# A change to a kernel

A Trainium2 kernel in raw Bass. Each change is traced through the code before it is run; then its result is given, and at the end why.

## The inputs

From the reference program:

~~~python
kernel_name = 'mk_recurrent_d1_jaxref_r8_8d5eb6'
~~~

The reference program's inputs, by name, type and shape:

~~~text
L0_attn_hidden_states: float32 [2, 1024, 512]
L0_attn_W_in: float32 [2048, 512]
L0_attn_conv_w: float32 [1024, 4]
L0_attn_conv_b: float32 [1024]
L0_attn_W_x: float32 [64, 1024]
L0_attn_W_dt: float32 [1024, 32]
L0_attn_b_dt: float32 [1024]
L0_attn_A_log: float32 [1024, 16]
L0_attn_D: float32 [1024]
L0_attn_W_out: float32 [512, 1024]
L0_ffn_gate_w: float32 [512, 8]
L0_ffn_expert_w: float32 [8, 512, 512]
~~~

## The kernel

This version passes the check below. Parts that the changes do not touch are left out, as marked.

~~~python
from contextlib import ExitStack
import concourse.bass as bass
from concourse import mybir
F32 = mybir.dt.float32
I32 = mybir.dt.int32
ALU = mybir.AluOpType
ACT = mybir.ActivationFunctionType
AX_X = mybir.AxisListType.X
P = 128
BATCH, SEQ, H = 2, 1024, 512
D_IN, N, K, R, E = 1024, 16, 4, 32, 8
TOK = BATCH * SEQ
TC = 512
NCH = TOK // TC
PER_ROW = SEQ // TC
NT = D_IN // P
HK = H // P
TT = TC // P
NG = 4
NQ = N // NG
CH = P // NG
NR = P // CH
UNITS = NR * NQ
# ... lines 24 to 28 left out
QUADS = NQ * TILES
RING = 4
REP = 16 * NR
RT = SEQ // P
SLOTS = 2 * RT + E - 1
ROWS = SLOTS * P
# ... lines 35 to 41 stand in the diff
    return SLOT_STEPS.get(NT * (c % PER_ROW) + t, (None, None))
def early_x(c, t):
# ... lines 44 to 48 left out
def on_pool(m):
    return m % NQ in POOL_QUADS.get(m // NQ % (PER_ROW * NT), ())
def dve_pairs(m):
    return m - pool_pairs(m)
def kept_states(m):
    c, rest = divmod(m, NQ * NT)
    kept = 2 * NQ * NT * ((c + 1) // 2)
    return kept + (2 * rest if c % PER_ROW < PER_ROW - 1 else 0)
def scan_moe(nc, x, wx_in, wg_in, wdt_in, wxp, wring, gate_w, means, a_log, conv_w, conv_b, d_skip,
             token_ids, route_consts, bc_dram, rep_rows, xn_rows, xnT_rows, order, slot_rows, s_rows, out):
    with ExitStack() as ctx:
# ... lines 60 to 63 left out
        def sem(name):
            return ctx.enter_context(nc.semaphore(name))
        xnT = sb("xnT", 2, HK, TC)
        w_out = sb("w_out", NT, H)
        drive = sb("drive", RING, NR, TC)
        rep = sb("rep", 2, NR, 2, TC)
# ... lines 70 to 80 left out
        b_all, c_all = sb("b_all", NQ, TC), sb("c_all", NQ, TC)
# ... lines 82 to 93 left out
        a_neg = sb("a_neg", NT * UNITS)
        cw, cb, dsk = sb("cw", NT * K), sb("cb", NT), sb("dsk", NT)
        ident = sb("ident", P)
# ... lines 97 to 104 left out
        ident_i, stats, mv = spare[0][:, 0:P], spare[1][:, 0:96], spare[1][:, 96:128]
        stats, mv = stats.rearrange("p (k f) -> p k f", f=6), mv.rearrange("p (k f) -> p k f", f=2)
        nv, nl, nr, nt_, m1 = (spare[1][:, 128 + 16 * k:144 + 16 * k] for k in range(5))
        logit, rank, cmp_ = (spare[2][:, 128 * k:128 * (k + 1)].rearrange("p (t e) -> p t e", e=E) for k in range(3))
        first, both, pos = (spare[0][:, 128 * k:128 * (k + 1)].rearrange("p (t e) -> p t e", e=E) for k in (1, 2, 3))
# ... lines 110 to 113 left out
        before, ones, slot_no = consts[:, 0:P], consts[:, P:2 * P], consts[:, 2 * P:2 * P + SLOTS]
        r1, r2, e1, e2, e_no = (spare[3][:, lo:lo + n] for lo, n in ((288, 16), (304, 16), (320, 16), (336, 16), (352, BATCH * SLOTS)))
        logit_T, past = res, res[:, 0:BATCH * SLOTS * E].rearrange("p (b j e) -> p b j e", j=SLOTS, e=E)
        x_in = rep[:, :, :, :, :].rearrange("p a r k t -> p (a r k) t")
        x_w = drive[:, 0:2, :, :].rearrange("p s r t -> p (s r) t")
        later_xnT = xy[:, 1, :, :].rearrange("p (c k) t -> p c k t", k=HK)
        second = [x_slot[:, :], xT_slot[:, :, :].rearrange("p k m -> p (k m)"), y_slot[:, :], res[:, :]]
        sc = ps("sc_ps", NR, TC)
        y_ps, x_ps, dt_ps, f_ps = ps("y_ps", TC), ps("x_ps", TC), ps("dt_ps", TC), ps("f_ps", TC)
        def x_bank(j):
            return (x_ps[:, :], sc[:, 2, :], sc[:, 3, :])[j % 3] if j < NT else x_ps[:, :]
        def padded(j):
            if j >= NT or j % 3 == 0:
                return x_pad[:, :]
            return drive[:, 1 + j % 3, 0:2, :].rearrange("p r t -> p (r t)")[:, 0:TC + K - 1]
        def out_bank(c, i):
            if c < NCH - 1:
                return x_ps[:, :] if i % 2 == 0 else f_ps[:, :]
            return (x_ps[:, :], dt_ps[:, :], f_ps[:, :], sc[:, 0, :])[i]
        def gate_bank(c, t):
            return x_ps if t == NT - 1 and c < NCH - 1 else dt_ps
        def residual(c, i):
            return w_ring[:, 1, i, :] if c < NCH - 1 else b_all[:, i, :]
        def xn_part(c, h):
# ... lines 138 to 143 stand in the diff
        s_wdt = sem("s_wdt")
        s_dtu = sem("s_dtu")
        s_wr = [sem(f"s_wr{s}") for s in range(2)]
# ... lines 147 to 153 stand in the diff
        s_res = [sem(f"s_res{c}") for c in range(NCH)]
        s_out = [sem(f"s_out{i}") for i in range(TT)]
        id_zero, id_ok = sem("id_zero"), sem("id_ok")
        stack_ok = sem("stack_ok")
        a_exp, a_ok = sem("a_exp"), sem("a_ok")
        dve_link, act_link = sem("dve_link"), sem("act_link")
# ... lines 160 to 162 left out
        lgT_mm, lgT_ok, lg_mm = sem("lgT_mm"), sem("lgT_ok"), sem("lg_mm")
        lg_d, lg_e = sem("lg_d"), sem("lg_e")
        pick_ok, pos_mm = sem("pick_ok"), sem("pos_mm")
        slot_ok, prob_ok = sem("slot_ok"), sem("prob_ok")
        tok_zero = sem("tok_zero")
        s_zero, s_xn = sem("s_zero"), sem("s_xn")
        s_scat, s_list = [sem(f"s_scat{b}") for b in range(BATCH)], sem("s_list")
# ... lines 170 to 184 left out
        decay_ok, drive_ok, scan_ok = sem("decay_ok"), sem("drive_ok"), sem("scan_ok")
# ... lines 186 to 192 left out
        x_t = x.rearrange("(n p) h -> n p h", p=P)
# ... lines 194 to 196 left out
        def column(t, q, r):
            return t * UNITS + q * NR + r
        def low_done(eng, m):
            if on_pool(m):
                eng.wait_ge(pool_ok, pool_pairs(m + 1))
# ... lines 202 to 216 stand in the diff
                             (cw[:, :], conv_w), (cb[:, :], conv_b), (dsk[:, :], d_skip),
                             (mean_w[0:SSM, :], means), (tok_ids[:, :], token_ids),
                             (consts[:, :], route_consts)):
                sp.dma_start(dst, src).then_inc(s_const, 16)
            for g in range(1, NCH):
                for i in range(TT):
                    sp.dma_start(x_in[:, g * TT + i, :], x_t[g * TT + i]).then_inc(s_x[g], 16)
# ... lines 224 to 235 left out
            for b in range(BATCH):
                sp.dma_start(order[b].rearrange("(p j) o -> p (j o)", p=P),
                             slot_tok[:, SLOTS * b:SLOTS * (b + 1)]).then_inc(s_zero, 16)
            for k in range(16):
                sp.wait_ge(xn_ok, k + 1)
                sp.dma_start(xn_rows[P * k:P * (k + 1), :], x_in[:, k, :]).then_inc(s_xn, 16)
# ... lines 242 to 244 left out
            def load_order(b):
                sp.wait_ge(s_scat[b], 16 * 2 * RT)
# ... lines 247 to 249 left out
            def load_expert(b, j):
# ... lines 251 to 254 left out
                row = sp.value_load(e_row[0:1, SLOTS * b + j:SLOTS * b + j + 1], min_val=0, max_val=P * (E - 1))
# ... lines 256 to 260 left out
            def spread(k):
                sp.wait_ge(s_dtu, 16 * (k + 1))
                if k >= 2:
                    sp.wait_ge(decay_ok, UNITS * (k - 1))
                    drives_done(sp, NQ * (k - 1))
# ... lines 266 to 272 stand in the diff
            def spread_rows(c, q, k, dst, done):
                rows = bc_dram[c, k:k + N, :].rearrange("(o g q) t -> q o g t", o=1, q=NQ)[q]
                sp.dma_start(dst[:, q, :], rows.broadcast_to([CH, NG, TC])).then_inc(done[q], 16)
            def spread_b(c, q):
                if q == 0:
                    sp.wait_ge(s_bc0, 16 * (c + 1))
                if c:
                    drives_done(sp, NQ * (NT * c - 1) + q + 1)
                spread_rows(c, q, 0, b_all, s_b)
            def spread_c(c, q):
                if c:
                    m = NQ * (NT * c - 1) + q
# ... lines 285 to 296 left out
            def load_residual(c):
                rows = x[TC * c:TC * (c + 1), :].rearrange("(i p) h -> p i h", p=P)
                if c == NCH - 1:
                    drives_done(sp, QUADS)
                    sp.dma_start(b_all[:, :, :], rows).then_inc(s_res[c], 16)
# ... lines 302 to 304 left out
                sp.dma_start(w_ring[:, 1, :, :], rows).then_inc(s_res[c], 16)
# ... lines 306 to 313 left out
            for n in range(TILES):
# ... lines 315 to 317 left out
                if n == 3:
                    for half in range(2):
                        sp.dma_start(w_out[:, HK * half:HK * (half + 1), :], wring[E + half]).then_inc(s_wo, 16)
# ... lines 321 to 371 left out
        def _(pool):
            pool.memset(ident_i[:, :], 0.0).then_inc(id_zero, 1)
            pool.wait_ge(id_zero, 1)
            pool.affine_select(out=ident[:, :], in_=ident_i[:, :], compare_op=ALU.not_equal, fill=1.0, base=0,
                               pattern=[[-1, P]], channel_multiplier=1).then_inc(id_ok, 1)
            pool.memset(slot_tok[:, :], 0).then_inc(tok_zero, 1)
            def put_in_order(b, lo, hi):
                for k in range(RT * b + lo, RT * b + hi):
                    for row in (row1, row2):
# ... lines 381 to 388 stand in the diff
            def gather_slot(b, j):
                if j is None:
# ... lines 391 to 400 left out
            def gather_pairs(c, lo, hi):
                b = c // PER_ROW
                if lo == 0:
# ... lines 404 to 406 left out
                for i in range(lo, hi):
# ... lines 408 to 413 left out
            def drives(m):
# ... lines 415 to 424 left out
                pool.tensor_tensor(drive[:, m % RING, :, :], rep[:, n % 2, :, 1, :],
                                   b_all[:, q:q + 1, :].broadcast_to([P, NR, TC]), ALU.mult).then_inc(drive_ok, 1)
            def low_products(m):
# ... lines 428 to 431 left out
                pool.wait_ge(scan_ok, NR * m + 2)
# ... lines 433 to 436 left out
                pool.tensor_tensor(drive[:, m % RING, 0:2, :], drive[:, m % RING, 0:2, :],
                                   c_all[:, q:q + 1, :].broadcast_to([P, 2, TC]), ALU.mult).then_inc(pool_ok, 1)
# ... lines 439 to 445 left out
            for n in range(TILES):
# ... lines 447 to 450 left out
                added = c - 1 if (c and even and t == 1) or (not even and t == NT - 1) else None
                drives(NQ * n + 2)
# ... lines 453 to 468 stand in the diff
                put_in_order(*puts_at(n, 2))
                if added is not None:
# ... lines 471 to 473 left out
                drives(NQ * n + 5)
                low_products(NQ * n + 3)
# ... lines 476 to 485 left out
                add_residual(NCH - 1, i)
        @block.scalar
# ... lines 488 to 494 stand in the diff
                ins.then_inc(act_link, 1)
                act.wait_ge(act_link, links[0])
            def copy_transposed(tiles):
                for k in tiles:
                    act.wait_ge(tr_mm, k + 1)
                    c, j = divmod(k, TT)
                    to = xnT[:, c, :, :] if c < 2 else later_xnT[:, c - 2, :, :]
                    act.copy(to[:, :, P * j:P * (j + 1)],
                             sc[:, k % 2, :].rearrange("p (k t) -> p k t", k=HK)).then_inc(tr_ev, 1)
            def copy_x(j):
                c, t = divmod(j, NT)
                kept = j - 2 if j < NT else j
                if kept > 0:
                    act.wait_ge(conv_ok, kept)
                    act.wait_ge(halo_ok, kept)
                pad = halo[:, t, :] if c % PER_ROW else no_halo[:, :]
                act.activation(padded(j)[:, 0:K - 1], pad, ACT.Copy).then_inc(pad_ok, 1)
                act.wait_ge(x_mm, j + 1)
                act.copy(padded(j)[:, K - 1:], x_bank(j)).then_inc(x_ev, 1)
                act.wait_ge(pad_ok, j + 1)
                act.wait_ge(x_ev, j + 1)
                act.activation(x_bank(j), padded(j)[:, 0:TC], ACT.Identity, scale=cw[:, t * K:t * K + 1],
                               bias=cb[:, t:t + 1]).then_inc(tap_ok, 1)
                act.activation(halo[:, t, :], padded(j)[:, TC:TC + K - 1], ACT.Copy).then_inc(halo_ok, 1)
            def silu_x(j):
                c, t = divmod(j, NT)
                act.wait_ge(conv_ok, j + 1)
                act.activation(xy[:, c % 2, t, :], xy[:, c % 2, t, :], ACT.Silu).then_inc(x_ok, 1)
            act.wait_ge(ln_v, 1)
            link(act.activation(nl[:, 0:TT], nv[:, 0:TT], ACT.Ln))
            act.activation(nr[:, 0:TT], nl[:, 0:TT], ACT.Exp, scale=-0.5).then_inc(ln_r, 1)
            act.wait_ge(s_const, 16 * 9)
            act.activation(a_neg[:, :], a_neg[:, :], ACT.Exp).then_inc(a_exp, 1)
            copy_transposed(range(TT))
            copy_x(0)
            copy_x(1)
            act.wait_ge(ln_v, 2)
            link(act.activation(nl[:, TT:], nv[:, TT:], ACT.Ln))
            act.activation(nr[:, TT:], nl[:, TT:], ACT.Exp, scale=-0.5).then_inc(ln_r, 1)
            act.preload_act_table_set(SILU)
# ... lines 535 to 544 stand in the diff
                if k:
                    act.wait_ge(dt_ok, k)
                act.activation(t_e[:, :], dt_ps[:, :], ACT.Abs).then_inc(abs_ok, 1)
                act.wait_ge(abs_ok, k + 1)
                act.activation(t_e[:, :], t_e[:, :], ACT.Exp, scale=-1.0).then_inc(exp_ok, 1)
# ... lines 550 to 552 left out
            def keep_dt(k):
# ... lines 554 to 556 left out
                act.copy(dt, dt_ps[:, :]).then_inc(dt_cp, 1)
            def keep_states(m, h):
                n, q = divmod(m, NQ)
# ... lines 560 to 562 left out
                lo = column(t, q, 2 * h)
                if h == 0 and on_pool(m):
                    last = drive[:, m % RING, 0:2, TC - 1]
                else:
                    last = sc[:, 2 * h:2 * h + 2, TC - 1]
                act.activation(state[:, lo:lo + 2], last, ACT.Copy).then_inc(state_ok, 1)
            def decays(m, h):
                n, q = divmod(m, NQ)
                if n >= TILES:
                    return
                t = n % NT
                if m:
                    if h:
                        act.wait_ge(high_ok, m)
                    elif on_pool(m - 1):
                        act.wait_ge(scan_ok, NR * (m - 1) + 2)
                    else:
                        act.wait_ge(low_ok, dve_pairs(m))
# ... lines 581 to 588 stand in the diff
                                   scale=a_neg[:, lo:lo + 1]).then_inc(decay_ok, 1)
            def copy_slot_T(b, j):
# ... lines 591 to 598 left out
                act.copy(xT_slot[:, :, :], f_ps[:, :].rearrange("p (k t) -> p k t", k=HK)).then_inc(xt_ev, 1)
            def copy_slot_y(b, j):
# ... lines 601 to 608 left out
                act.copy(y_slot[:, :], f_ps[:, :]).then_inc(f_ev, 1)
# ... lines 610 to 615 left out
            def copy_out(c, i):
# ... lines 617 to 619 left out
                act.copy(moe[:, i, :], x_ps[:, :]).then_inc(s_ev, 1)
# ... lines 621 to 630 left out
            def diagonal(n):
                if n:
                    act.wait_ge(skip_mm, n)
                act.activation(diag[:, :], ident[:, :], ACT.Copy, scale=dsk[:, n % NT:n % NT + 1]).then_inc(diag_ok, 1)
# ... lines 635 to 647 left out
            def silu_moe(c, lo, hi):
                act.wait_ge(comb_ok, TT * c + hi)
                act.activation(moe[:, lo:hi, :], moe[:, lo:hi, :], ACT.Silu).then_inc(moe_ok, hi - lo)
# ... lines 651 to 655 left out
            def rms_root(c):
                act.wait_ge(mean_mm, c + 1)
                link(act.activation(t_w[0:SSM, :], x_ps[0:SSM, :], ACT.Ln, bias=eps[0:SSM, 0:1]))
                act.activation(t_w[0:SSM, :], t_w[0:SSM, :], ACT.Exp, scale=-0.5).then_inc(ssm_r, 1)
# ... lines 660 to 673 stand in the diff
                b, even = c // PER_ROW, c % PER_ROW == 0
                first_slot, second_slot = slots_at(c, t)
                left_slot = slots_at((n - 1) // NT, (n - 1) % NT)[1] if n else None
# ... lines 677 to 683 stand in the diff
                    keep_dt(n + 1)
                copy_slot_y(b, left_slot)
# ... lines 686 to 693 left out
                decays(m + 1, 0)
                if early is not None:
                    copy_x(NT * (c + 1) + early)
                decays(m + 1, 1)
# ... lines 698 to 702 left out
                decays(m + 2, 0)
# ... lines 704 to 730 left out
                elif n + 2 < TILES:
                    softplus(n + 2)
                decays(m + 4, 0)
# ... lines 734 to 738 left out
        def _(dve):
            links = [0]
            def link(ins):
                links[0] += 1
                ins.then_inc(dve_link, 1)
                dve.wait_ge(dve_link, links[0])
            def newton(v, r, t):
                link(dve.tensor_tensor(t, v, r, ALU.mult))
                link(dve.tensor_tensor(t, t, r, ALU.mult))
                link(dve.tensor_scalar(t, t, -0.5, 1.5, ALU.mult, ALU.add))
                link(dve.tensor_tensor(r, r, t, ALU.mult))
            dve.memset(dt_in[:, :], 1.0).then_inc(dve_link, 1)
# ... lines 751 to 764 stand in the diff
                dve.wait_ge(dve_link, links[0])
                dve.tensor_scalar(nv[:, lo:hi], mv[:, lo:hi, 1], LN_EPS, None, ALU.add).then_inc(ln_v, 1)
            def normalise(tiles):
                for k in tiles:
                    dve.tensor_scalar(x_in[:, k, :], x_in[:, k, :], mv[:, k, 0:1], nr[:, k:k + 1],
                                      ALU.subtract, ALU.mult).then_inc(xn_ok, 1)
# ... lines 771 to 777 stand in the diff
            link(dve.tensor_reduce(stack[:, :], ident[:, :].rearrange("p (c g) -> p c g", g=NG), AX_X, ALU.add))
# ... lines 779 to 785 stand in the diff
                    dve.wait_ge(lg_mm, 1)
                    link(dve.tensor_copy(logit[:, :, :].rearrange(per_chunk, j=TT),
                                         sc[:, 3, :].rearrange("p (j c f) -> p c j f", c=NCH, f=CH)[:, :, :, 0:E]))
                    link(dve.tensor_reduce(m1, logit[:, :, :], AX_X, ALU.max))
                    link(dve.memset(rank[:, :, :], 0.0))
                for e in range(lo, hi):
                    if e:
                        dve.tensor_tensor(cmp_[:, :, 0:e], logit[:, :, e:e + 1].broadcast_to([P, 16, e]),
                                          logit[:, :, 0:e], ALU.is_gt).then_inc(dve_link, 1)
                        links[0] += 1
                    dve.tensor_tensor(cmp_[:, :, e:E], logit[:, :, e:e + 1].broadcast_to([P, 16, E - e]),
                                      logit[:, :, e:E], ALU.is_ge).then_inc(dve_link, 1)
                    links[0] += 1
                    dve.wait_ge(dve_link, links[0])
                    link(dve.tensor_tensor(rank[:, :, :], rank[:, :, :], cmp_[:, :, :], ALU.add))
                if hi < E:
                    return
                link(dve.tensor_tensor(logit[:, :, :], logit[:, :, :],
                                       m1.rearrange("p (t o) -> p t o", o=1).broadcast_to([P, 16, E]),
                                       ALU.subtract))
                dve.sem_inc(lg_d, 1)
                link(dve.tensor_scalar(first[:, :, :], rank[:, :, :], 1.0, None, ALU.is_le))
                link(dve.tensor_scalar(both[:, :, :], rank[:, :, :], 2.0, None, ALU.is_le))
# ... lines 809 to 816 stand in the diff
                    link(dve.tensor_tensor(ah[:, :, j, :], ah[:, :, j - 1, :], in_tile[:, :, j - 1, :], ALU.add))
                link(dve.tensor_tensor(count[:, :, :], ah[:, :, RT - 1, :], in_tile[:, :, RT - 1, :], ALU.add))
                link(dve.tensor_scalar(tiles[:, :, :], count[:, :, :], 0.0, None, ALU.is_gt))
                for j in range(1, RT):
# ... lines 821 to 823 left out
                for e in range(1, E):
                    link(dve.tensor_tensor(tile0[:, :, e], tile0[:, :, e - 1], tiles[:, :, e - 1], ALU.add))
                link(dve.tensor_tensor(tile1[:, :, :], tile0[:, :, :], tiles[:, :, :], ALU.add))
                link(dve.tensor_tensor(pos[:, :, :], ahead[:, :, :], earlier, ALU.add))
                for b in range(BATCH):
                    link(dve.scalar_tensor_tensor(out=pos[:, RT * b:RT * (b + 1), :],
                                                  in0=tile0[:, b:b + 1, :].broadcast_to([P, RT, E]), scalar=float(P),
                                                  in1=pos[:, RT * b:RT * (b + 1), :], op0=ALU.mult, op1=ALU.add))
                link(dve.tensor_tensor(both[:, :, :], both[:, :, :], first[:, :, :], ALU.subtract))
                for pick, r, row in ((first, r1, row1), (both, r2, row2)):
                    link(dve.tensor_tensor(sel[:, :, :], pick[:, :, :], pos[:, :, :], ALU.mult))
                    link(dve.tensor_reduce(r, sel[:, :, :], AX_X, ALU.add))
                    link(dve.tensor_copy(row[:, :], r))
                for b in range(BATCH):
                    link(dve.tensor_tensor(past[:, b, :, :], tile1[:, b:b + 1, :].broadcast_to([P, SLOTS, E]),
# ... lines 839 to 843 left out
                dve.sem_inc(slot_ok, 1)
            def route_weights():
                dve.wait_ge(lg_e, 1)
                for pick, e_sum in ((first, e1), (both, e2)):
                    link(dve.tensor_tensor(sel[:, :, :], pick[:, :, :], logit[:, :, :], ALU.mult))
                    link(dve.tensor_reduce(e_sum, sel[:, :, :], AX_X, ALU.add))
                link(dve.tensor_tensor(r1, e1, e2, ALU.add))
                link(dve.reciprocal(r1, r1))
                link(dve.tensor_tensor(p1[:, :], e1, r1, ALU.mult))
                dve.tensor_tensor(p2[:, :], e2, r1, ALU.mult).then_inc(prob_ok, 1)
            def convolve(j):
                c, t = divmod(j, NT)
                dve.wait_ge(tap_ok, j + 1)
                if c == 1:
                    dve.wait_ge(s_stage, 16 * (NCH - 2))
                    dve.wait_ge(lgT_mm, 1)
                if c >= 2:
                    dve.wait_ge(o_mm, TT * (c - 1))
                for k in range(1, K):
                    tap = dve.scalar_tensor_tensor(out=x_bank(j) if k < K - 1 else xy[:, c % 2, t, :], in0=padded(j)[:, k:k + TC],
                                                   scalar=cw[:, t * K + k:t * K + k + 1], in1=x_bank(j),
                                                   op0=ALU.mult, op1=ALU.add)
                    if k < K - 1:
# ... lines 867 to 880 stand in the diff
                dve.wait_ge(ln_ok, k + 1)
                link(dve.scalar_tensor_tensor(out=dt_ps[:, :], in0=dt_ps[:, :], scalar=0.0, in1=t_e[:, :],
                                              op0=ALU.max, op1=ALU.add))
                link(dve.scalar_tensor_tensor(out=dt_ps[:, :], in0=t_w[:, :], scalar=-1.0, in1=dt_ps[:, :],
                                              op0=ALU.add, op1=ALU.subtract))
                dve.tensor_tensor(dt_ps[:, :], t_l[:, :], dt_ps[:, :], ALU.subtract).then_inc(sp_ok, 1)
                dve.wait_ge(sp_ok, k + 1)
                dve.wait_ge(x_ok, k + 1)
                if k:
                    dve.wait_ge(s_dtu, 16 * k)
                dve.tensor_tensor(u, dt_ps[:, :], xy[:, c % 2, t, :], ALU.mult).then_inc(dt_ok, 1)
# ... lines 892 to 898 stand in the diff
                    dve.wait_ge(state_ok, kept_states(m - NQ * NT) + h + 1)
                for r in (2 * h, 2 * h + 1):
                    lo = column(t, q, r)
                    to = drive[:, m % RING, r, :] if h == 0 and on_pool(m) else sc[:, r, :]
                    dve.wait_ge(decay_ok, NR * m + r + 1)
                    dve.tensor_tensor_scan(to, sc[:, r, :], drive[:, m % RING, r, :],
                                           state[:, lo:lo + 1] if follows else 0.0,
                                           ALU.mult, ALU.add).then_inc(scan_ok, 1)
            def products(m, h):
                n, q = divmod(m, NQ)
                c, t = divmod(n, NT)
                dve.wait_ge(scan_ok, NR * m + 2 * h + 2)
                if t == 0:
                    dve.wait_ge(s_c[q], 16 * (c + 1))
                dve.tensor_tensor(drive[:, m % RING, 2 * h:2 * h + 2, :], sc[:, 2 * h:2 * h + 2, :],
                                  c_all[:, q:q + 1, :].broadcast_to([P, 2, TC]),
                                  ALU.mult).then_inc(high_ok if h else low_ok, 1)
            def low(m):
                scans(m, 0)
                if not on_pool(m):
                    products(m, 0)
            def high(m):
                scans(m, 1)
                products(m, 1)
            def gate_tile(n):
                c, t = divmod(n, NT)
                dve.wait_ge(sum_ok, NQ * (n + 1))
                dve.wait_ge(g_ok, n + 1)
                dve.tensor_tensor(xy[:, c % 2, t, :], y_ps[:, :], gate[:, :], ALU.mult).then_inc(gated, 1)
            def combine(c):
                for i in range(TT):
                    k = TT * c + i
                    dve.wait_ge(scaled, k + 1)
                    dve.scalar_tensor_tensor(out=moe[:, i, :], in0=second[i], scalar=p2[:, k:k + 1], in1=moe[:, i, :],
                                             op0=ALU.mult, op1=ALU.add).then_inc(comb_ok, 1)
            def out_tile(c, i):
# ... lines 935 to 940 left out
                dve.tensor_tensor(moe[:, i, :], s_part, moe[:, i, :], ALU.mult).then_inc(o_mul, 1)
            def rms(c):
                dve.wait_ge(ssm_r, c + 1)
                r, mean, tmp = t_w[0:SSM, :], x_ps[0:SSM, :], t_l[0:SSM, :]
                link(dve.scalar_tensor_tensor(out=mean, in0=mean, scalar=RMS_EPS, in1=r, op0=ALU.add, op1=ALU.mult))
                link(dve.tensor_tensor(mean, mean, r, ALU.mult))
                link(dve.scalar_tensor_tensor(out=tmp, in0=mean, scalar=-3.0, in1=r, op0=ALU.add, op1=ALU.mult))
                if c:
                    dve.wait_ge(s_bc0, 16 * c)
# ... lines 950 to 966 stand in the diff
                early, late = early_x(c, t), late_x(c, t)
                chunk_end = t == NT - 1 and c < NCH - 1
# ... lines 969 to 978 stand in the diff
                    step_sizes(n + 1)
                low(m + 1)
                if early is not None:
                    convolve(NT * (c + 1) + early)
                if after_odd and t == 2:
                    out_tile(c - 1, 3)
                high(m + 1)
                low(m + 2)
                if after_odd and t == 1:
                    out_tile(c - 1, 0)
                high(m + 2)
                if late is not None:
                    convolve(NT * (c + 1) + late)
# ... lines 992 to 996 left out
                low(m + 3)
# ... lines 998 to 1014 left out
        def _(pe):
            pe.wait_ge(id_ok, 1)
            def transposes(tiles):
                for k in tiles:
                    pe.wait_ge(xn_ok, k + 1)
                    if k >= 2:
                        pe.wait_ge(tr_ev, k - 1)
                    for h in range(HK):
                        last = pe.transpose(sc[:, k % 2, P * h:P * (h + 1)], x_in[:, k, P * h:P * (h + 1)],
                                            ident[:, :])
                    last.then_inc(tr_mm, 1)
            def router_logits():
                for h in range(HK):
                    for c in range(NCH):
                        last = pe.matmul(f_ps[CH * c:CH * (c + 1), :], w_gate[:, h, :],
                                         xn_part(c, h), start=(h == 0), stop=(h == HK - 1))
                last.then_inc(lgT_mm, 1)
            def turn_logits():
                pe.wait_ge(lgT_ok, 1)
                for j in range(TT):
                    last = pe.transpose(sc[:, 3, P * j:P * (j + 1)], logit_T[:, P * j:P * (j + 1)], ident[:, :])
                last.then_inc(lg_mm, 1)
# ... lines 1037 to 1043 stand in the diff
                c, t = divmod(j, NT)
                for h in range(HK):
                    last = pe.matmul(x_bank(j), w(h), xnT[:, c % 2, h, :],
                                     start=(h == 0), stop=(h == HK - 1))
                last.then_inc(x_mm, 1)
            def next_x(j):
# ... lines 1050 to 1052 left out
                if t == 0:
# ... lines 1054 to 1058 left out
                    elif c >= 2:
                        pe.wait_ge(o_mul, TT * (c - 1))
                project_x(j, lambda h: w_x[:, h, :])
            def add_ssm(c, t):
                pe.wait_ge(x_ok, NT * c + t + 1)
                mm = pe.matmul(dt_ps[0:SSM, :], w_ssm[:, t, :], xy[:, c % 2, t, :], start=(t == 0), stop=(t == NT - 1))
                if t == NT - 1:
                    mm.then_inc(ssm_mm, 1)
            def means_of(c):
                pe.wait_ge(sq_ok, c + 1)
                pe.wait_ge(x_ok, NT * (c + 1))
                pe.matmul(x_ps[0:SSM, :], mean_w[0:SSM, :], t_e[0:SSM, :], start=True, stop=True).then_inc(mean_mm, 1)
            def step_sizes(k):
                c, t = divmod(k, NT)
                if t == 0:
                    pe.wait_ge(dtin_ok, c + 1)
                if k:
                    pe.wait_ge(dt_ok, k)
                    pe.wait_ge(dt_cp, k)
                if k >= 2:
                    pe.wait_ge(g_ok, k - 1)
                pe.wait_ge(s_wdt, 16)
                pe.matmul(dt_ps[:, :], w_dt[:, t, :], dt_in[:, :], start=True, stop=True).then_inc(dt_mm, 1)
# ... lines 1082 to 1095 left out
            def turn_slot(b, j):
# ... lines 1097 to 1104 left out
                for h in range(HK):
                    last = pe.transpose(f_ps[:, P * h:P * (h + 1)], x_slot[:, P * h:P * (h + 1)], ident[:, :])
                last.then_inc(xt_mm, 1)
            def expert(b, j):
# ... lines 1109 to 1114 left out
                for h in range(HK):
                    last = pe.matmul(f_ps[:, :], xT_slot[:, h, :], w_ring[:, j % 2, h, :],
                                     start=(h == 0), stop=(h == HK - 1))
                last.then_inc(f_mm, 1)
            def skip(n):
# ... lines 1120 to 1123 left out
                pe.matmul(y_ps[:, :], diag[:, :], xy[:, c % 2, t, :], start=True, stop=False).then_inc(skip_mm, 1)
            def sums(m):
                low_done(pe, m)
                pe.wait_ge(high_ok, m + 1)
                for r in range(NR):
                    last = pe.matmul(y_ps[CH * r:CH * (r + 1), :], stack[:, :], drive[:, m % RING, r, :],
                                     start=False, stop=(m % NQ == NQ - 1))
                last.then_inc(sum_ok, 1)
            def out_tile(c, i, lo=0, hi=NT):
# ... lines 1133 to 1135 left out
                pe.wait_ge(gated, NT * c + hi)
# ... lines 1137 to 1148 left out
                elif lo == 0:
                    if i == 0:
                        pe.wait_ge(s_ev, TT * (b + 1))
                    elif i == 1:
                        pe.wait_ge(g_ok, TILES)
                    elif i == 2:
# ... lines 1155 to 1158 left out
                for t in range(lo, hi):
                    last = pe.matmul(bank, xy[:, c % 2, t, P * i:P * (i + 1)], w_out[:, t, :],
                                     start=(t == 0), stop=(t == NT - 1))
                if hi == NT:
                    last.then_inc(o_mm, 1)
            transposes(range(TT))
            pe.wait_ge(s_const, 16 * 9)
            pe.wait_ge(s_xw, 16)
            pe.wait_ge(tr_ev, TT)
            for t in range(NT):
                if t >= 3:
# ... lines 1170 to 1187 stand in the diff
                m = NQ * n
                b, even = c // PER_ROW, c % PER_ROW == 0
# ... lines 1190 to 1193 left out
                if chunk_end:
                    step_sizes(n + 1)
# ... lines 1196 to 1253 left out
    for lo, count in ((0, R), (R, N), (R + N, N)):
# ... lines 1255 to 1293 left out
~~~

## The check

Each version is built for the chip and then run in the instruction-level simulator with its race detector on. The run must end, and the outputs must be finite and agree with the reference within bounds. A version can fail by a data race, a semaphore race, a deadlock, NaN or inf, wrong values, a read of memory that it has not written, or a refusal by the build. The simulator fills memory that was never written with NaN and refuses most reads of bytes that still belong to an earlier tile.

## Change 1, to the kernel above

~~~diff
--- before.py
+++ after.py
@@ -35,7 +35,6 @@
 POOL_QUADS = {k: (0, 1, 2) if 1 < k < 14 else () for k in range(16)}
 SLOT_STEPS = {2: (None, 0), 3: (1, 2), 4: (3, 4), 5: (5, 6), 6: (7, 8), 7: (9, 10),
               8: (11, 12), 9: (13, 14), 10: (15, 16), 11: (17, 18), 12: (19, 20), 13: (21, 22)}
-TURNS = {2: range(4, 6), 3: range(6, 8), 4: range(8, 10), 5: range(10, 12), 6: range(12, 14), 7: range(14, 16)}
 EARLY_X = {3: 1, 4: 3, 5: 5, 6: 7}
 LATE_X = {2: 0, 3: 2, 4: 4, 5: 6}
 def slots_at(c, t):
@@ -138,6 +137,7 @@
             return xnT[:, c, h, :] if c < 2 else later_xnT[:, c - 2, h, :]
         first_ok = sem("first_ok")
         s_const = sem("s_const")
+        s_x0 = [sem(f"s_x0_{i}") for i in range(TT)]
         s_x = [sem(f"s_x{g}") for g in range(NCH)]
         s_xw = sem("s_xw")
         s_wx, s_wg = sem("s_wx"), sem("s_wg")
@@ -147,7 +147,7 @@
         s_bc0 = sem("s_bc0")
         s_b = [sem(f"s_b{q}") for q in range(NQ)]
         s_c = [sem(f"s_c{q}") for q in range(NQ)]
-        s_rep = [sem(f"s_rep{a}") for a in range(2)]
+        s_rep = [[sem(f"s_rep{a}_{h}") for h in range(2)] for a in range(2)]
         s_wo = sem("s_wo")
         s_stage, s_xnT = sem("s_stage"), sem("s_xnT")
         s_ev, s_keep, s_s = sem("s_ev"), sem("s_keep"), sem("s_s")
@@ -202,15 +202,16 @@
             else:
                 eng.wait_ge(low_ok, dve_pairs(m + 1))
         def drives_done(eng, count):
-            eng.wait_ge(first_ok, 1)
+            eng.wait_ge(first_ok, 2)
             if count > 1:
                 eng.wait_ge(drive_ok, count - 1)
         def rep_landed(eng, k):
-            eng.wait_ge(s_rep[k % 2], REP * (k // 2 + 1))
+            for h in range(2):
+                eng.wait_ge(s_rep[k % 2][h], REP // 2 * (k // 2 + 1))
         @block.sync
         def _(sp):
             for i in range(TT // 2):
-                sp.dma_start(x_in[:, i, :], x_t[i]).then_inc(s_x[0], 16)
+                sp.dma_start(x_in[:, i, :], x_t[i]).then_inc(s_x0[i], 16)
             sp.dma_start(x_w[:, :, :].rearrange("p t (k m) -> p t k m", k=HK),
                          wx_in.rearrange("t p k m -> p t k m")).then_inc(s_xw, 16)
             for dst, src in ((a_neg[:, :], a_log), (w_ssm[:, :, :], wxp), (w_gate[:, :, :], gate_w),
@@ -266,7 +267,7 @@
                 for r in range(NR):
                     rows = rep_rows[k % 2, CH * r:CH * (r + 1), :].rearrange("c (o f) -> c o f", o=1)
                     sp.dma_start(rep[:, k % 2, r, :, :].rearrange("p k t -> p (k t)"),
-                                 rows.broadcast_to([CH, NG, 2 * TC])).then_inc(s_rep[k % 2], 16)
+                                 rows.broadcast_to([CH, NG, 2 * TC])).then_inc(s_rep[k % 2][r // 2], 16)
             def store_rows(c):
                 sp.wait_ge(dtin_ok, c + 1)
                 sp.dma_start(bc_dram[c], dt_in[R:R + 2 * N, :]).then_inc(s_bc0, 16)
@@ -381,8 +382,10 @@
                         pool.indirect_dma_start(order[b][:, :], bass.IndirectOffsetOnAxis(ap=row[:, k:k + 1], axis=0),
                                                 tok_ids[:, k:k + 1], None).then_inc(s_scat[b], 16)
             def puts_at(n, q):
-                if n < 2:
-                    return 0, NQ * n + q, NQ * n + q + 1
+                if n == 0:
+                    return 0, (0, 0, 1, 3)[q], (0, 1, 3, 4)[q]
+                if n == 1:
+                    return 0, NQ + q, NQ + q + 1
                 if n < 6 and q in (0, 2):
                     return 1, 2 * (n - 2) + q // 2, 2 * (n - 2) + q // 2 + 1
                 return 0, 0, 0
@@ -453,16 +456,16 @@
                 low_products(NQ * n)
                 if after_odd or after_even:
                     gather_pairs(c - 1, 0, 2)
-                if n == 0:
-                    pool.wait_ge(slot_ok, 1)
-                    pool.wait_ge(s_const, 16 * 9)
-                    pool.wait_ge(s_zero, 16 * BATCH)
                 put_in_order(*puts_at(n, 0))
                 gather_slot(b, second_slot)
                 drives(NQ * n + 3)
                 low_products(NQ * n + 1)
                 if after_odd or after_even:
                     gather_pairs(c - 1, 2, TT)
+                if n == 0:
+                    pool.wait_ge(slot_ok, 1)
+                    pool.wait_ge(s_const, 16 * 9)
+                    pool.wait_ge(s_zero, 16 * BATCH)
                 put_in_order(*puts_at(n, 1))
                 drives(NQ * n + 4)
                 low_products(NQ * n + 2)
@@ -488,7 +491,7 @@
         def _(act):
             links = [0]
             for i in range(TT // 2, TT):
-                act.dma_start(x_in[:, i, :], x_t[i]).then_inc(s_x[0], 16)
+                act.dma_start(x_in[:, i, :], x_t[i]).then_inc(s_x0[i], 16)
             act.preload_act_table_set(LNEXP)
             def link(ins):
                 links[0] += 1
@@ -535,10 +538,10 @@
             silu_x(0)
             for t in range(2, NT):
                 copy_x(t)
-                copy_transposed(TURNS[t])
+                if t == NT - 1:
+                    copy_transposed(range(TT, 6))
                 silu_x(t - 1)
-            act.wait_ge(lgT_mm, 1)
-            act.copy(logit_T[:, :], f_ps[:, :]).then_inc(lgT_ok, 1)
+            copy_transposed(range(6, 10))
             silu_x(NT - 1)
             def softplus(k):
                 act.wait_ge(dt_mm, k + 1)
@@ -581,8 +584,8 @@
                     keep_states(m - 1, h)
                     if (m - 1) // (NQ * NT) % PER_ROW < PER_ROW - 1:
                         act.wait_ge(state_ok, kept_states(m - 1) + h + 1)
-                if q == 0 and h == 0:
-                    rep_landed(act, n)
+                if q == 0:
+                    act.wait_ge(s_rep[n % 2][h], REP // 2 * (n // 2 + 1))
                 for r in (2 * h, 2 * h + 1):
                     lo = column(t, q, r)
                     act.activation(sc[:, r, :], rep[:, n % 2, r, 0, :], ACT.Exp,
@@ -660,14 +663,18 @@
             rms(0)
             act.preload_act_table_set(LNEXP)
             rms_root(0)
+            copy_transposed(range(10, 16))
             softplus(0)
             keep_dt(0)
+            act.wait_ge(lgT_mm, 1)
+            act.copy(logit_T[:, :], f_ps[:, :]).then_inc(lgT_ok, 1)
             keep_rows(0)
-            act.wait_ge(lg_d, 1)
-            act.activation(logit[:, :, :], logit[:, :, :], ACT.Exp).then_inc(lg_e, 1)
             softplus(1)
             act.wait_ge(a_ok, 1)
             decays(0, 0)
+            decays(0, 1)
+            act.wait_ge(lg_d, 1)
+            act.activation(logit[:, :, :], logit[:, :, :], ACT.Exp).then_inc(lg_e, 1)
             for n in range(TILES):
                 c, t = divmod(n, NT)
                 m = NQ * n
@@ -677,7 +684,8 @@
                 early, late, left = early_x(c, t), late_x(c, t), late_x(c, t - 1)
                 chunk_end = t == NT - 1 and c < NCH - 1
                 rms_tile = t == NT - 2 and c < NCH - 1
-                decays(m, 1)
+                if n:
+                    decays(m, 1)
                 if chunk_end:
                     softplus(n + 1)
                 elif t < NT - 1:
@@ -751,14 +759,16 @@
             dve.memset(no_halo[:, :], 0.0).then_inc(dve_link, 1)
             dve.memset(eps[:, :], RMS_EPS).then_inc(dve_link, 1)
             links[0] += 3
-            def variances(chunks):
-                for g in chunks:
+            def spreads(g):
+                if g:
                     dve.wait_ge(s_x[g], 16 * TT)
-                    for k in range(g * TT, (g + 1) * TT):
-                        dve.bn_stats(stats[:, k, :], x_in[:, k, :]).then_inc(dve_link, 1)
-                        links[0] += 1
+                for k in range(g * TT, (g + 1) * TT):
+                    if g == 0:
+                        dve.wait_ge(s_x0[k], 16)
+                    dve.bn_stats(stats[:, k, :], x_in[:, k, :]).then_inc(dve_link, 1)
+                    links[0] += 1
+            def variances(lo, hi):
                 dve.wait_ge(dve_link, links[0])
-                lo, hi = chunks[0] * TT, (chunks[-1] + 1) * TT
                 for k in range(lo, hi):
                     dve.bn_aggr(mv[:, k, :], stats[:, k, :]).then_inc(dve_link, 1)
                     links[0] += 1
@@ -771,7 +781,8 @@
             def roots(count, lo, hi):
                 dve.wait_ge(ln_r, count)
                 newton(nv[:, lo:hi], nr[:, lo:hi], nt_[:, lo:hi])
-            variances([0])
+            spreads(0)
+            variances(0, TT)
             roots(1, 0, TT)
             normalise(range(TT))
             dve.wait_ge(id_ok, 1)
@@ -779,7 +790,6 @@
             dve.sem_inc(stack_ok, 1)
             dve.wait_ge(a_exp, 1)
             dve.tensor_scalar(a_neg[:, :], a_neg[:, :], -1.0, None, ALU.mult).then_inc(a_ok, 1)
-            variances(list(range(1, NCH)))
             per_chunk, per_row = "p (c j) e -> p c j e", "p (b j) e -> p b j e"
             def route_ranks(lo, hi):
                 if lo == 0:
@@ -809,8 +819,8 @@
                 dve.sem_inc(pick_ok, 1)
             def route_rows():
                 dve.wait_ge(pos_mm, 1)
-                earlier = y_ps[:, 0:128].rearrange("p (t e) -> p t e", e=E)
-                in_tile = y_ps[:, 128:256].rearrange("p (b j e) -> p b j e", j=RT, e=E)
+                earlier = f_ps[:, 0:128].rearrange("p (t e) -> p t e", e=E)
+                in_tile = f_ps[:, 128:256].rearrange("p (b j e) -> p b j e", j=RT, e=E)
                 ah = ahead[:, :, :].rearrange(per_row, j=RT)
                 link(dve.memset(ahead[:, :, :], 0.0))
                 for j in range(1, RT):
@@ -867,14 +877,21 @@
                         link(tap)
                     else:
                         tap.then_inc(conv_ok, 1)
+            spreads(1)
+            spreads(2)
+            convolve(0)
+            spreads(3)
+            variances(TT, NCH * TT)
+            convolve(1)
+            roots(2, TT, NCH * TT)
             dve.wait_ge(dve_link, links[0])
-            convolve(0)
-            roots(2, TT, NCH * TT)
-            normalise(TURNS[2])
-            convolve(1)
-            for t in range(2, NT):
-                if t + 1 in TURNS:
-                    normalise(TURNS[t + 1])
+            convolve(2)
+            normalise(range(TT, 2 * TT))
+            convolve(3)
+            normalise(range(2 * TT, 3 * TT))
+            convolve(4)
+            normalise(range(3 * TT, 4 * TT))
+            for t in range(5, NT):
                 convolve(t)
             def step_sizes(k):
                 c, t = divmod(k, NT)
@@ -892,7 +909,9 @@
             def scans(m, h):
                 n, q = divmod(m, NQ)
                 c, t = divmod(n, NT)
-                if h == 0:
+                if m == 0:
+                    dve.wait_ge(first_ok, h + 1)
+                elif h == 0:
                     drives_done(dve, m + 1)
                 follows = c % PER_ROW > 0
                 if follows:
@@ -950,17 +969,20 @@
                     dve.wait_ge(dt_mm, NT * c)
                 dve.scalar_tensor_tensor(out=dt_in[0:SSM, :], in0=tmp, scalar=-0.5, in1=dt_ps[0:SSM, :],
                                          op0=ALU.mult, op1=ALU.mult).then_inc(dtin_ok, 1)
-            route_ranks(0, E // 2)
             rms(0)
-            route_ranks(E // 2, E)
             step_sizes(0)
-            route_rows()
-            route_weights()
-            rep_landed(dve, 0)
+            route_ranks(0, E)
             dve.wait_ge(s_b[0], 16)
             dve.wait_ge(conv_ok, NT)
-            dve.tensor_tensor(drive[:, 0, :, :], rep[:, 0, :, 1, :],
-                              b_all[:, 0:1, :].broadcast_to([P, NR, TC]), ALU.mult).then_inc(first_ok, 1)
+            for h in range(2):
+                dve.wait_ge(s_rep[0][h], REP // 2)
+                dve.tensor_tensor(drive[:, 0, 2 * h:2 * h + 2, :], rep[:, 0, 2 * h:2 * h + 2, 1, :],
+                                  b_all[:, 0:1, :].broadcast_to([P, 2, TC]), ALU.mult).then_inc(first_ok, 1)
+                scans(0, h)
+                products(0, h)
+                if h == 0:
+                    route_rows()
+            route_weights()
             for n in range(TILES):
                 c, t = divmod(n, NT)
                 m = NQ * n
@@ -969,10 +991,11 @@
                 rms_tile = t == NT - 2 and c < NCH - 1
                 even = c % PER_ROW == 0
                 after_odd, after_even = c and even, not even
-                low(m)
-                if n == 0:
+                if n:
+                    low(m)
+                    high(m)
+                else:
                     step_sizes(1)
-                high(m)
                 if n:
                     gate_tile(n - 1)
                 if chunk_end:
@@ -1037,7 +1060,7 @@
             def count_pairs():
                 pe.wait_ge(pick_ok, 1)
                 for k, m in enumerate((before, ones)):
-                    last = pe.matmul(y_ps[:, P * k:P * (k + 1)], m, both[:, :, :].rearrange("p t e -> p (t e)"),
+                    last = pe.matmul(f_ps[:, P * k:P * (k + 1)], m, both[:, :, :].rearrange("p t e -> p (t e)"),
                                      start=True, stop=True)
                 last.then_inc(pos_mm, 1)
             def project_x(j, w):
@@ -1170,18 +1193,19 @@
                     pe.wait_ge(conv_ok, t - 2)
                 project_x(t, lambda h: x_w[:, t, P * h:P * (h + 1)])
                 if t >= 2:
-                    transposes(TURNS[t])
                     add_ssm(0, t - 2)
+            transposes(range(TT, 6))
             add_ssm(0, NT - 2)
+            transposes(range(6, 10))
+            add_ssm(0, NT - 1)
+            means_of(0)
+            transposes(range(10, 16))
+            step_sizes(0)
             pe.wait_ge(tr_ev, NCH * TT)
             router_logits()
-            add_ssm(0, NT - 1)
             turn_logits()
-            means_of(0)
-            step_sizes(0)
+            step_sizes(1)
             count_pairs()
-            step_sizes(1)
-            pe.wait_ge(slot_ok, 1)
             pe.wait_ge(stack_ok, 1)
             for n in range(TILES):
                 c, t = divmod(n, NT)
~~~

### Trace

1. The diff, in order.
 - `TURNS` is removed.
 - New semaphores: `s_x0[0..3]`, and `s_rep[a][h]` in place of `s_rep[a]`.
 - `drives_done` waits `first_ok` 2. `rep_landed` waits both halves at `REP//2`.
 - The x loads of group 0 signal `s_x0[i]`, on SP and ACT. The spread DMA signals `s_rep[k%2][r//2]`.
 - Pool: `puts_at` for n=0 shifts to three quarters, and the `slot_ok` wait moves before q=1.
 - ACT: transposed copies run 4-5, 6-9, 10-15. The copy of `f_ps` to `logit_T` moves after `keep_dt(0)`. `decays(0,1)` moves before the `lg_d` wait. Half waits on `s_rep` appear in `decays`.
 - DVE: statistics are split, normalise runs in three blocks, and `route_ranks` comes after `step_sizes(0)`. The first drive is done in halves mixed with scans and `route_rows`. The counts are read from `f_ps`.
 - PE: the order of transposes and logits changes, `count_pairs` writes `f_ps`, and the `slot_ok` wait goes.

2. `s_rep` counts. REP is 16*4=64. Each half gets two DMAs of 16, so 32 per trip: `REP//2*(k//2+1)` is 32 for k=0,1 and 64 for k=2. Rows r=0,1 go to half 0 and r=2,3 to half 1, and `decays(m,h)` at q=0 reads `rep` rows 2h and 2h+1. The counts match.

3. `s_x0`: four tiles, one DMA each of 16, two on SP and two on ACT. `spreads(0)` waits 16 on `s_x0[k]` for k 0..3. Groups 1..3 still wait `s_x[g]` at 64. No printed reader of `s_x[0]` remains.

4. Does the new transpose order stall? PE at t=7 issues `project_x(7)` and `add_ssm(0,5)`, which needs x_ok 6; ACT gives this with `silu_x(5)` at t=6. PE then transposes 4 and 5, ACT copies them at t=7 and runs `silu_x(6)`, and `add_ssm(0,6)` gets x_ok 7. Tiles 6..9 are copied before `silu_x(7)`, and PE issues them before `add_ssm(0,7)`. Tiles 10..15 come after `means_of(0)` on PE and after `rms_root(0)` on ACT. DVE finishes normalise before `convolve(5)`, without needing any of those transposes. No cycle.

5. Does `spread(0)` overwrite `x_in`, which aliases `rep`? `rep[:,0]` holds x_in tiles 0..7. The spread waits `s_dtu` 16, which comes after `dt_ok` 1, which needs dt_mm 1; PE issues that matmul after `transposes(range(10, 16))`. The stores `s_xn` are unchanged, and the lines between them and `spread(0)` are partly left out. The transposes are therefore read first, for `rep[:,1]` too.

6. `f_ps` for the counts. Router logits fill it, ACT copies it with `lgT_ok`, PE waits `lgT_ok` in `turn_logits`, and only then issues `count_pairs` behind `pick_ok`. DVE reads after `pos_mm`. The next writers of `f_ps` are the slot transposes, whose data come from gathers behind `slot_ok`, sent after DVE's reads. `y_ps` no longer carries the counts, so the lost `slot_ok` wait on PE protects nothing there.

7. The first drive. DVE waits `conv_ok` 8 and `s_b[0]`, then writes `drive[:,0,0:2]`; x_w reads are over by then. `scans(0,0)` waits `first_ok` 1 and decay_ok r+1, `products(0,0)` waits scan_ok 2, and then `route_rows` waits `pos_mm`. PE reaches `count_pairs` after `step_sizes(1)`, which needs dt_ok 1 and dt_cp 1. Both come earlier than this point. Pool waits `slot_ok` after `drives(3)`; slots 1..3 are free, and `low_products(1)` is not a pool quad since `POOL_QUADS[0]` is empty. Puts 0, then 1-2, then 3 cover all four of n=0. No stall.

8. PSUM bank `sc[:,3]`. Who uses it around routing? `turn_logits` writes it: `pe.transpose(sc[:, 3, ...])`, `lg_mm` 1. DVE reads it in `route_ranks`: `dve.wait_ge(lg_mm, 1)`, then `tensor_copy(logit..., sc[:, 3, :]...)`. ACT writes it in `decays(0,1)`, whose loop is r=2,3: `act.activation(sc[:, r, :], rep[...], ACT.Exp, ...)`. Previously ACT passed `act.wait_ge(lg_d, 1)` before this write, and `lg_d` is incremented by DVE after the copy. Now `decays(0,1)` stands above that wait.

9. Does another wait order the ACT write after the DVE read? With m=0 the `if m:` block, including `high_ok`, is skipped. What remains is `s_rep[0][1]` at 32. That follows from `spread(0)`, `s_dtu` 16 and the results of DVE `step_sizes(0)`. DVE runs `step_sizes(0)` before `route_ranks(0, E)`, so this chain starts ahead of the copy. `softplus(1)` waits dt_mm 2, from PE `step_sizes(1)`, issued after `turn_logits` but before `count_pairs` with its `pick_ok`; it orders PE's write only. Its `dt_ok` 1 is again `step_sizes(0)`. `a_ok` is earlier still.

10. Could a left-out line close it? DVE's signals after the copy and before the scans are `dve_link`, `lg_d`, `pick_ok` and `first_ok`. `slot_ok` comes after `scans(0,0)`. The printed consumer of `pick_ok` is `count_pairs`, behind everything ACT needs. ACT's part of softplus and `keep_rows(0)` is partly left out; no printed line supplies the order. The DMA chain takes some microseconds, so DVE will usually copy first, but nothing enforces it. The Trainium skill's PSUM page says two engines on one bank and quadrant must be guarded by a semaphore, as the hardware does not arbitrate.

11. The other rows. `sc[:,0]` and `sc[:,1]` were last read by ACT's own transposed copies. `sc[:,2]` was last used by `convolve(7)`, covered by ACT's wait on conv_ok 8 in `silu_x(7)`. Only row 3 is open.

12. Weighing: counts, aliases and the new order close. The open place is ACT's Exp into `sc[:,3]` against DVE's copy of the turned logits out of it, with the `lg_d` wait now behind the write. The forecast is a data race on that bank; a pass remains possible if a left-out wait supplies the order.

Verdict before the run: it fails with a data race (chance of passing: 17 in 100).

### Result

The version failed with a data race.

~~~text
PsumBankConflict: PSUM bank conflict (core 0): Activation WRITE(sc_ps) and the earlier DVE READ(sc_ps) both use PSUM bank 3, partitions 0-31, and nothing orders them: the earlier instruction is DVE instruction #96 and engine Activation is only synchronized with DVE instructions through #95.
Prior Instruction I-5147 : DVE TensorCopy wait:S[lg_mm]>=1 out=[dt.float32@moe_set+1024:[[2048, 128], [1, 128]]] in=[dt.float32@sc_ps_set+1536:[[2048, 128], [32, 4], [128, 4], [1, 8]]]  update:S[dve_link]++1
Current Instruction I-2462 : ACT Activation out=[dt.float32@sc_ps_set+1536:[[2048, 128], [1, 512]]] in=[dt.float32@rep_set+3072:[[8192, 128], [1, 512]], 0, dt.float32@a_neg_set+3:[[128, 128], [1, 1]], 0] func=ActivationFunctionType.Exp  update:S[decay_ok]++1
~~~

## Trying a fix

Steps 8 to 10 already found this fault. The message's ACT Activation, with `a_neg` offset 3 and `rep` offset 3072, is row 3 of `decays(0, 1)`; DVE instruction #96 is the `lg_mm` copy from `sc[:, 3, :]`. The wait for `lg_d` must precede those decays.

~~~diff
--- before.py
+++ after.py
@@ -673,6 +673,6 @@
             act.wait_ge(a_ok, 1)
             decays(0, 0)
+            act.wait_ge(lg_d, 1)
             decays(0, 1)
-            act.wait_ge(lg_d, 1)
             act.activation(logit[:, :, :], logit[:, :, :], ACT.Exp).then_inc(lg_e, 1)
             for n in range(TILES):
~~~

DVE raises `lg_d` in `route_ranks(0, E)` only after the linked copy has completed, so row 3 is free when ACT writes it. DVE reaches that increment before it waits for any `decay_ok`, so the earlier wait closes no cycle. The Exp of `logit` still follows both decays. The risk is a second fault in the moved routing, hidden behind this one, or in left-out buffer aliases; a pass is the likelier outcome. Chance of passing: 82 in 100.

The patched version passed the check.

The run confirms that waiting for `lg_d` before `decays(0, 1)` removes the conflict; the patched version was not run on a chip. The patch cures it but orders more than needed: `lg_d` follows the whole ranking, so rows 2 and 3 lose that overlap. "The wait for `lg_d` must precede those decays" is too strong: only row 3 needs order, and a semaphore raised right after the copy would do.

## Why change 1 failed

The rule comes from the message, and the Trainium skill's PSUM page agrees: two engines on one bank and quadrant need a semaphore. Before the change `act.wait_ge(lg_d, 1)`, written for the Exp of `logit`, stood ahead of the loop's first `decays(m, 1)`, and DVE ran the copy in `route_ranks` before `step_sizes(0)`, so ACT's wait for `dt_ok` 1 covered the copy too; the change took away both. On a chip an overlap raises `PSUM_COLLISION`, and an early Exp would replace the logits; the schedule may hide both.

The trace in hindsight. The forecast was right, by the real cause. Step 8 decided it: it set the copy against the Exp for r=3 and named the moved `lg_d` wait. Step 9 showed that none of ACT's other waits covers the DVE copy: `s_rep`, `dt_ok` and `a_ok` rest on DVE work that comes before it, and `dt_mm` 2 orders only PE's write. Step 10's remark that DVE "will usually copy first" is a guess about timing that no run on a chip tested; its doubt whether a left-out line supplies the order is settled by the message: none does. Steps 5 and 10 lean on partly left-out lines. Steps 2, 4, 6 and 7 raised no fault, and the patched version keeps the code they treat and passed, which supports them in the simulator only.

To carry over. When a block that reads or writes a PSUM bank is hoisted above a semaphore wait, list every access, read or write, by other engines to that bank in the same quadrants, and check that a remaining wait orders each of them against the block, especially in a first trip whose guards are skipped.
